# A change to a kernel

A Trainium2 kernel in raw Bass. Each change is traced through the code before it is run; then its result is given, and at the end why.

## The inputs

From the reference program:

~~~python
kernel_name = 'mk_flamingo_gated_d1_seqx_r8_04e664'
~~~

The reference program's inputs, by name, type and shape:

~~~text
x: float32 [32, 64, 512]
ctx_1024: float32 [32, 64, 128]
g_xattn: float32 [1]
g_ffn: float32 [1]
L0_xattn_Wq: float32 [64, 64]
L0_xattn_Wk: float32 [64, 64]
L0_xattn_Wv: float32 [64, 64]
L0_xattn_Wskip: float32 [64, 64]
L0_ffn_A: float32 [64, 16, 512]
L0_ffn_B: float32 [64, 512, 16]
L0_ffn_Wr: float32 [64, 512]
~~~

## The kernel

This version passes the check below. Parts that the changes do not touch are left out, as marked.

~~~python
from contextlib import ExitStack
import concourse.bass as bass
from concourse import mybir
F32 = mybir.dt.float32
F32R = mybir.dt.float32r
ALU = mybir.AluOpType
ACT = mybir.ActivationFunctionType
AX_X = mybir.AxisListType.X
P = 128
EPS = 1e-5
REPLACED = -3.0e38
FFN_SCALING = 32.0 / 16
class Tile:
    def __init__(self, number, rounds=None):
        self.number, self.rounds = number, rounds
    def __add__(self, k):
        return Tile(self.number + k, self.rounds)
    @property
    def parity(self):
        return self.number % 2
    def count(self, per_tile, more=0):
        fixed = per_tile * self.number + more
        return fixed if self.rounds is None else self.rounds * (2 * per_tile) + fixed
    def pair_count(self, per_pair, more=0):
        fixed = per_pair * (self.number // 2) + more
        return fixed if self.rounds is None else self.rounds * per_pair + fixed
    def dma_count(self, more=0):
        return self.pair_count(16, 16 * more)
def after(engine, semaphore, value):
    if not isinstance(value, int) or value > 0:
        engine.wait_ge(semaphore, value)
def after_apart(engine, semaphore, value):
    after(engine, semaphore, value)
    engine.nop(nofuse=True)
def flamingo_block(nc, x, ctx, g_xattn, g_ffn, Wq, Wk, Wv, Wskip, A, B, Wr, out):
    batches, C, N = x.shape
    M = ctx.shape[2]
    K, RANK, D = A.shape
    TILES = batches * C // P
    NCH = N // P
    DCH = D // P
    KR = K * RANK
    KCH = KR // P
    RPC = P // K
    TOP = 8
    FIRST_FULL, LAST_FULL = 4, TILES - 2
    PREPARED = 2
    ROUNDS = (LAST_FULL - FIRST_FULL + 1) // 2
    x_t = x.rearrange("(t b) c n -> t (b c) n", b=2)
# ... lines 50 to 53 left out
    with ExitStack() as stack:
        def sb(name, shape, dt=F32):
            return stack.enter_context(nc.sbuf_tensor(name, shape, dt))
        def bank(name):
            return stack.enter_context(nc.psum_tensor(name, [P, 512], F32))
        def sem(name):
            return stack.enter_context(nc.semaphore(name))
# ... lines 61 to 68 left out
        ident = sb("ident", [P, P])
# ... lines 70 to 73 left out
        ws_bd = sb("ws_bd", [P, P])
        ws_hi = sb("ws_hi", [P, P], F32R)
        ws_lo = sb("ws_lo", [P, P], F32R)
        wr_t = sb("wr_t", [P, DCH, K])
        a_hi = sb("a_hi", [P, DCH, KR], F32R)
        a_lo = sb("a_lo", [P, DCH, KR], F32R)
        b_hi = sb("b_hi", [P, KCH, D], F32R)
        b_lo = sb("b_lo", [P, KCH, D], F32R)
        minus_half = sb("minus_half", [P, 1])
# ... lines 83 to 102 left out
        x1_held = [sb(f"x1_held{u}", [P, N]) for u in range(2)]
        stats2 = sb("stats2", [P, 6])
        mean_var2 = sb("mean_var2", [P, 2])
        rstd2 = sb("rstd2", [P, 2])
        xf = sb("xf", [P, N])
        xft = sb("xft", [P, NCH, P])
        xft_hi = sb("xft_hi", [P, NCH, 2 * P], F32R)
        xft_lo = sb("xft_lo", [P, NCH, 2 * P], F32R)
        scores = sb("scores", [P, K])
# ... lines 112 to 118 left out
        gate_rec = sb("gate_rec", [P, 1])
        gates = sb("gates", [P, 2, K])
        gates_t = sb("gates_t", [P, 2 * P])
        hg = sb("hg", [P, 2, 4 * P])
        hgt_hi = sb("hgt_hi", [P, KCH, 2 * P], F32R)
        hgt_lo = sb("hgt_lo", [P, KCH, 2 * P], F32R)
        result = [sb(f"result{u}", [P, N]) for u in range(2)]
        ps_e = [bank("ps_e0"), bank("ps_e1")]
        ps_pt = bank("ps_pt")
        ps_yx = bank("ps_yx")
        ps_gv = bank("ps_gv")
        ps_h = [bank("ps_h0"), bank("ps_h1")]
        ps_out = bank("ps_out")
        ps_result = [ps_h[0], ps_out]
        ps_scores = [ps_out, ps_h[1]]
        ps_gates = [ps_h[1], ps_out]
        v_blocks = "p (q c) -> p q c"
        qk_in = sem("qk_in")
        g_in = sem("g_in")
# ... lines 138 to 147 left out
        zeroed = sem("zeroed")
        qk_t = sem("qk_t")
        vs_t = sem("vs_t")
        wr_transposed = sem("wr_transposed")
        a_t = sem("a_t")
        qk_ready = sem("qk_ready")
        wv_ready = sem("wv_ready")
        ws_ready = sem("ws_ready")
        wr_t_made = sem("wr_t_made")
        a_hi_made = sem("a_hi_made")
        a_lo_made = sem("a_lo_made")
        b_hi_made = sem("b_hi_made")
        b_lo_made = sem("b_lo_made")
# ... lines 161 to 165 left out
        xf_turned = sem("xf_turned")
        scores_made = sem("scores_made")
        gates_turned = sem("gates_turned")
        h_made = sem("h_made")
        out_made = sem("out_made")
# ... lines 171 to 175 left out
        xft_hi_made = sem("xft_hi_made")
        gate_exp_made = sem("gate_exp_made")
        hgt_hi_made = sem("hgt_hi_made")
        held = sem("held")
        ln1_step = sem("ln1_step")
        xn_made = sem("xn_made")
        g_lo_made = sem("g_lo_made")
# ... lines 183 to 186 left out
        x1_made = sem("x1_made")
        ln2_step = sem("ln2_step")
        xf_made = sem("xf_made")
        xft_made = sem("xft_made")
        xft_lo_made = sem("xft_lo_made")
        top_step = sem("top_step")
        gates_t_made = sem("gates_t_made")
        hg_made = sem("hg_made")
        hgt_lo_made = sem("hgt_lo_made")
        result_made = sem("result_made")
        rstd1_step = sem("rstd1_step")
        xn_lo_made = sem("xn_lo_made")
        norm_made = sem("norm_made")
        rstd2_step = sem("rstd2_step")
        def stages(number):
            return (PREPARED <= number + 1 < TILES,) + tuple(0 <= number - back < TILES for back in range(4))
        def steps(engine, step):
# ... lines 204 to 208 left out
            for i in range(FIRST_FULL + 2 * ROUNDS, TILES + 3):
                step(Tile(i), *stages(i))
        def is_step(i, number):
            return i.rounds is None and i.number == number
        a_banks = [ps_h[1], ps_out, ps_h[0]]
        A_GROUPS = 2 * DCH
        b_view = b_raw[:].rearrange("p c (d j r) -> p c j d r", j=KCH, r=RPC)
        def a_group(g):
            return g % DCH, g // DCH
# ... lines 218 to 240 left out
            def step(i, prep, attend, route, second, third):
                o = i + -3
                if attend and (i.rounds is not None or i.number + 2 < TILES):
                    after(sp, v_made, i.count(1, 1))
                    t2 = (i + 2).count(1)
                    sp.dma_start(ct[i.parity][:], ctx_t[t2]).then_inc(ctx_in[i.parity], 16)
                if third:
                    after(sp, result_made, o.count(1, 1))
                    sp.dma_start(out_t[o.count(1)], result[o.parity][:]).then_inc(stored, 16)
                if attend and (i.rounds is not None or i.number + 2 < TILES):
                    after(sp, x1_made, i.count(1, 1))
                    sp.dma_start(xt[i.parity][:], x_t[t2]).then_inc(x_in[i.parity], 16)
# ... lines 253 to 261 left out
            def split_b(c):
                pool.wait_ge(b_hi_made, c + 1)
                nc.gpsimd.tensor_tensor(b_lo[:, :, c * P:(c + 1) * P], b_view[:, c, :, :, 0],
                                        b_hi[:, :, c * P:(c + 1) * P].bitcast(F32), ALU.subtract).then_inc(b_lo_made, 1)
# ... lines 266 to 270 left out
            def split_xn(p):
                after(pool, xn_hi_made, p.count(1, 1))
                nc.gpsimd.tensor_tensor(xn_lo[p.parity][:], xn[:], xn_hi[p.parity][:].bitcast(F32), ALU.subtract).then_inc(xn_lo_made, 1)
# ... lines 274 to 299 left out
        def _(act):
# ... lines 301 to 304 left out
            def split_a(groups):
                for g in groups:
                    c, half = a_group(g)
                    col = half * 512
                    act.wait_ge(a_t, g + 1)
                    nc.scalar.activation(a_hi[:, c, col:col + 512], a_banks[g % 3][:], ACT.Copy).then_inc(a_hi_made, 1)
            def split_b(c):
                act.wait_ge(b_in[c], 16 * RPC)
                nc.scalar.activation(b_hi[:, :, c * P:(c + 1) * P], b_view[:, c, :, :, 0], ACT.Copy).then_inc(b_hi_made, 1)
            def split_xn(p):
                after(act, xn_made, p.count(1, 1))
                nc.scalar.activation(xn_hi[p.parity][:], xn[:], ACT.Copy).then_inc(xn_hi_made, 1)
            def split_g(p, bank):
                after(act, g_made, p.count(1, 1))
                for b in range(2):
                    g = nc.scalar.activation(g_hi[p.parity][b * C:(b + 1) * C, b, :], bank[b * C:(b + 1) * C, 0:M], ACT.Copy)
                g.then_inc(g_hi_made, 1)
            def split_v(p, bank):
                after(act, v_made, p.count(1, 1))
                nc.scalar.activation(v_hi[p.parity][:].rearrange(v_blocks, c=C)[:, ::3, :],
                                     bank[:, P:2 * P].rearrange(v_blocks, c=C), ACT.Copy).then_inc(v_hi_made, 1)
            act.wait_ge(zeroed, 8)
            split_xn(Tile(0))
            split_g(Tile(0), ps_gv)
            split_g(Tile(1), ps_h[1])
            split_v(Tile(0), ps_out)
            act.wait_ge(wr_transposed, 1)
            nc.scalar.activation(wr_t[:], ps_pt[:, 0:DCH * K].rearrange("p (c k) -> p c k", c=DCH), ACT.Copy).then_inc(wr_t_made, 1)
            split_xn(Tile(1))
            split_v(Tile(1), ps_h[0])
            def step(i, prep, attend, route, second, third):
                f, t, pair = i + -1, i + -2, i + (-2 - i.parity)
                def exps(s):
                    after(act, max_made, i.count(2, s + 1))
                    after(act, norm_made, i.count(2, s - 1))
                    for q in range(4):
                        e = nc.scalar.activation(prob[:, s, q], ps_e[s][:, q * M:(q + 1) * M], ACT.Exp,
                                                 bias=minus_max[:, s, q:q + 1], accum_out=prob_sum[:, s, q:q + 1])
                    e.then_inc(exp_made, 1)
                def high_hg(g):
                    after(act, hg_made, pair.pair_count(4, g + 1))
                    if g == 0:
                        after(act, out_made, pair.count(1))
                    nc.scalar.activation(hgt_hi[:, 2 * g:2 * g + 2, :].rearrange("p j t -> p (j t)"), hg[:, g % 2, :],
                                         ACT.Copy).then_inc(hgt_hi_made, 1)
                def pt_half(s):
                    after(act, pt_made, i.count(2, s + 1))
                    nc.scalar.activation(pt_hi[:, :, s * 256:(s + 1) * 256], ps_pt[:].rearrange("p (b n) -> p b n", b=2), ACT.Copy).then_inc(pt_hi_made, 1)
                def high_xft():
                    after(act, xft_made, f.count(1, 1))
                    after(act, h_made, f.pair_count(4))
                    nc.scalar.activation(xft_hi[:, :, f.parity * P:(f.parity + 1) * P], xft[:], ACT.Copy).then_inc(xft_hi_made, 1)
                odd = i.parity == 1
                if attend:
                    exps(0)
                if odd and third:
                    high_hg(2)
                if route and not odd:
                    high_xft()
                if attend:
                    exps(1)
# ... lines 366 to 371 left out
                if second:
                    after(act, x1_made, t.count(1, 1))
                    after(act, result_made, (i + -4).count(1, 1))
                    nc.scalar.activation(x1_held[i.parity][:], x1[i.parity][:], ACT.Copy).then_inc(held, 1)
                if odd and third:
                    high_hg(3)
                if attend:
                    pt_half(0)
                if route and odd:
                    high_xft()
                if is_step(i, 0):
                    split_a(range(0, 2))
                if route:
# ... lines 385 to 394 left out
                if is_step(i, 1):
                    split_b(2)
                    split_b(3)
                if not odd and second:
                    high_hg(0)
                    high_hg(1)
            steps(act, step)
        @block.vector
        def _(dve):
# ... lines 404 to 411 left out
            def split_a(groups):
                for g in groups:
                    c, half = a_group(g)
                    col = half * 512
                    dve.wait_ge(a_hi_made, g + 1)
                    nc.vector.tensor_tensor(a_lo[:, c, col:col + 512], a_banks[g % 3][:],
                                            a_hi[:, c, col:col + 512].bitcast(F32), ALU.subtract).then_inc(a_lo_made, 1)
            def split_g(p, bank):
                for b in range(2):
                    own = slice(b * C, (b + 1) * C)
                    g = nc.vector.tensor_tensor(g_lo[p.parity][own, b, :], bank[own, 0:M], g_hi[p.parity][own, b, :].bitcast(F32), ALU.subtract)
                g.then_inc(g_lo_made, 1)
            def split_v(p, bank):
                nc.vector.tensor_tensor(v_lo[p.parity][:].rearrange(v_blocks, c=C)[:, ::3, :], bank[:, P:2 * P].rearrange(v_blocks, c=C),
                                        v_hi[p.parity][:].bitcast(F32).rearrange(v_blocks, c=C)[:, ::3, :], ALU.subtract).then_inc(v_lo_made, 1)
            def statistics(p):
                after(dve, x_in[p.parity], p.dma_count(1))
                nc.vector.bn_stats(stats1[:], xt[p.parity][:]).then_inc(ln1_step, 1)
                after_apart(dve, ln1_step, p.count(2, 1))
                nc.vector.bn_aggr(mean_var1[:], stats1[:]).then_inc(ln1_step, 1)
            def normalize(p):
                after(dve, rstd1_step, p.count(2, 2))
                after(dve, ln1_step, p.count(2, 2))
                after(dve, xn_lo_made, p.count(1))
                nc.vector.tensor_scalar(xn[:], xt[p.parity][:], mean_var1[:, 0:1], rstd1[:, 0:1], ALU.subtract, ALU.mult).then_inc(xn_made, 1)
# ... lines 437 to 453 left out
            for b in range(2):
                own = slice(b * C, (b + 1) * C)
                nc.vector.tensor_scalar(ws_bd[own, own], ps_e[1][own, C:2 * C], tanh_g[own, 0:1], None, ALU.mult).then_inc(ws_ready, 1)
            statistics(Tile(1))
            dve.wait_ge(g_hi_made, 2)
            split_g(Tile(1), ps_h[1])
            normalize(Tile(1))
            dve.wait_ge(ws_ready, 2)
            nc.vector.tensor_copy(ws_hi[:], ws_bd[:]).then_inc(ws_ready, 1)
            dve.wait_ge(ws_ready, 3)
            nc.vector.tensor_tensor(ws_lo[:], ws_bd[:], ws_hi[:].bitcast(F32), ALU.subtract).then_inc(ws_ready, 1)
            def rest_of_setup():
                dve.wait_ge(v_hi_made, 1)
                split_v(Tile(0), ps_out)
                dve.wait_ge(v_hi_made, 2)
                split_v(Tile(1), ps_h[0])
            def step(i, prep, attend, route, second, third):
                p, f, o = i + 1, i + -1, i + -3
                pair = i + (-2 - i.parity)
                def multiply(g):
                    after(dve, h_made, pair.pair_count(4, g + 1))
                    after(dve, hgt_lo_made, pair.pair_count(4, g - 1))
                    if g == 0:
                        dve.wait_ge(gates_t_made, pair.count(1, 2))
                    nc.vector.tensor_tensor(hg[:, g % 2, :].rearrange("p (j t) -> p j t", j=2),
                                            ps_h[g % 2][:].rearrange("p (j t) -> p j t", j=2),
                                            gates_t[:].unsqueeze(1).to_broadcast([P, 2, 2 * P]), ALU.mult).then_inc(hg_made, 1)
                def low_hg(g):
                    after(dve, hgt_hi_made, pair.pair_count(4, g + 1))
                    if g == 0:
                        after(dve, out_made, pair.count(1))
                    nc.vector.tensor_tensor(hgt_lo[:, 2 * g:2 * g + 2, :].rearrange("p j t -> p (j t)"), hg[:, g % 2, :],
                                            hgt_hi[:, 2 * g:2 * g + 2, :].rearrange("p j t -> p (j t)").bitcast(F32),
                                            ALU.subtract).then_inc(hgt_lo_made, 1)
                def largest(s):
                    after(dve, e_made, i.count(2, s + 1))
                    nc.vector.tensor_reduce(minus_max[:, s, :], ps_e[s][:].rearrange("p (q m) -> p q m", q=4),
                                            axis=AX_X, op=ALU.max, negate=True).then_inc(max_made, 1)
                def reciprocals(s):
                    after(dve, exp_made, i.count(2, s + 1))
                    nc.vector.reciprocal(prob_rec[:, s, :], prob_sum[:, s, :]).then_inc(rec_made, 1)
                def pt_half(s):
                    after(dve, pt_hi_made, i.count(2, s + 1))
                    half = slice(s * 256, (s + 1) * 256)
                    nc.vector.tensor_tensor(pt_lo[:, :, half], ps_pt[:].rearrange("p (b n) -> p b n", b=2),
                                            pt_hi[:, :, half].bitcast(F32), ALU.subtract).then_inc(pt_lo_made, 1)
                def normalize_x1():
                    after(dve, rstd2_step, f.count(2, 2))
                    after(dve, ln2_step, f.count(2, 2))
                    nc.vector.tensor_scalar(xf[:], x1[f.parity][:], mean_var2[:, 0:1], rstd2[:, 0:1], ALU.subtract, ALU.mult).then_inc(xf_made, 1)
                def copy_xft():
                    after(dve, xf_turned, f.count(1, 1))
                    after(dve, scores_made, f.count(1))
                    after(dve, xft_lo_made, f.count(1))
                    nc.vector.tensor_copy(xft[:].rearrange("p c t -> p (c t)"), ps_yx[:]).then_inc(xft_made, 1)
                def low_xft():
                    after(dve, xft_hi_made, f.count(1, 1))
                    after(dve, h_made, f.pair_count(4))
                    own = slice(f.parity * P, (f.parity + 1) * P)
                    nc.vector.tensor_tensor(xft_lo[:, :, own], xft[:], xft_hi[:, :, own].bitcast(F32), ALU.subtract).then_inc(xft_lo_made, 1)
                def finish():
                    after(dve, out_made, o.count(1, 1))
                    after(dve, held, o.count(1, 1))
                    after(dve, stored, o.count(16))
                    nc.vector.tensor_tensor(result[o.parity][:], ps_result[o.parity][:], x1_held[o.parity][:], ALU.add).then_inc(result_made, 1)
                def top_scores():
                    after(dve, scores_made, f.count(1, 1))
                    nc.vector.tensor_copy(scores[:], ps_scores[f.parity][:, 0:K]).then_inc(top_step, 1)
                    after_apart(dve, top_step, f.count(9, 1))
                    nc.vector.max(top16[:, 0:TOP], scores[:]).then_inc(top_step, 1)
                    after_apart(dve, top_step, f.count(9, 2))
                    nc.vector.match_replace(scores_less8[:], top16[:, 0:TOP], scores[:], REPLACED).then_inc(top_step, 1)
                    after_apart(dve, top_step, f.count(9, 3))
                    nc.vector.max(top16[:, TOP:2 * TOP], scores_less8[:]).then_inc(top_step, 1)
                    nc.vector.tensor_scalar(minus_top[:], top16[:, 0:1], -1.0, None, ALU.mult).then_inc(top_step, 1)
                    after_apart(dve, top_step, f.count(9, 5))
                    nc.vector.match_replace(scores_less16[:], top16[:, TOP:2 * TOP], scores_less8[:], REPLACED).then_inc(top_step, 1)
# ... lines 531 to 547 left out
                    multiply(2)
                if attend:
                    largest(1)
                if route:
                    copy_xft()
                if is_step(i, 0):
                    rest_of_setup()
                if attend:
                    reciprocals(0)
                if odd and third:
                    low_hg(2)
                if is_step(i, 1):
                    split_a(range(6, A_GROUPS))
                if prep:
                    after(dve, v_hi_made, p.count(1, 1))
                    split_g(p, ps_gv)
                    split_v(p, ps_gv)
                    statistics(p)
                if route and not odd:
                    low_xft()
                if attend:
                    reciprocals(1)
                if odd and third:
                    multiply(3)
                if not odd and third:
                    finish()
                if route:
                    top_scores()
                if odd and third:
                    low_hg(3)
                if attend:
                    pt_half(0)
                if route and odd:
                    low_xft()
                if is_step(i, 0):
                    split_a(range(0, 2))
                if route:
                    make_gates()
                if prep:
                    normalize(p)
                if attend:
                    pt_half(1)
                if is_step(i, 0):
                    split_a(range(2, 5))
                if odd and third:
                    finish()
                if route:
                    after(dve, gates_turned, f.count(1, 1))
                    nc.vector.tensor_copy(gates_t[:, f.parity * P:(f.parity + 1) * P], ps_gates[f.parity][:, 0:P]).then_inc(gates_t_made, 1)
                if not odd and second:
                    multiply(0)
                    multiply(1)
# ... lines 600 to 614 left out
        def _(pe):
# ... lines 616 to 632 left out
            def g_product(p, bank):
                after(pe, ctx_in[p.parity], p.dma_count(1))
                nc.tensor.matmul(bank[:, 0:M], qk_bd[:], ct[p.parity][:], start=True, stop=True).then_inc(g_made, 1)
            def v_product(p, bank):
                nc.tensor.matmul(bank[:, P:2 * P], ct[p.parity][:], wv_bd[:], start=True, stop=True).then_inc(v_made, 1)
            pe.wait_ge(qk_ready, 2)
            g_product(Tile(0), ps_gv)
            g_product(Tile(1), ps_h[1])
            pe.wait_ge(wv_ready, 2)
            v_product(Tile(0), ps_out)
            pe.wait_ge(wr_in, 16)
            for c in range(DCH):
                w = nc.tensor.transpose(ps_pt[:, c * K:(c + 1) * K], wr[:, c * P:(c + 1) * P], ident[0:K, 0:K])
            w.then_inc(wr_transposed, 1)
            v_product(Tile(1), ps_h[0])
            pe.wait_ge(zeroed, 11)
            pe.wait_ge(ws_ready, 2)
            def split_product(dst, hi_l, lo_l, hi_r, lo_r, start, stop):
                nc.tensor.matmul(dst, hi_l, hi_r, start=start, stop=False)
                nc.tensor.matmul(dst, hi_l, lo_r, start=False, stop=False)
                return nc.tensor.matmul(dst, lo_l, hi_r, start=False, stop=stop)
            def step(i, prep, attend, route, second, third):
# ... lines 655 to 672 left out
                def xf_transposes():
                    after(pe, xf_made, f.count(1, 1))
                    for c in range(NCH):
                        w = nc.tensor.transpose(ps_yx[:, c * P:(c + 1) * P], xf[:, c * P:(c + 1) * P], ident[:])
                    w.then_inc(xf_turned, 1)
                def score_product():
                    after(pe, xft_made, f.count(1, 1))
                    after(pe, gates_t_made, f.count(1))
                    for c in range(DCH):
                        w = nc.tensor.matmul(ps_scores[f.parity][:, 0:K], xft[:, c], wr_t[:, c], start=c == 0, stop=c == DCH - 1)
                    w.then_inc(scores_made, 1)
                def gate_transpose():
                    after(pe, top_step, f.count(9, 9))
                    if odd and third:
                        after(pe, hg_made, pair.pair_count(4, 4))
                    if not odd:
                        after(pe, result_made, (i + -3).count(1, 1))
                    nc.tensor.transpose(ps_gates[f.parity][:, 0:P], gates[:].rearrange("p r k -> p (r k)"), ident[:]).then_inc(gates_turned, 1)
                def hidden(g):
                    if g == 0:
                        after(pe, xft_lo_made, pair.count(1, 2))
                        after(pe, result_made, pair.count(1, -1))
                    if g == 1:
                        after(pe, top_step, pair.count(9, 10))
                    if g >= 2:
                        after(pe, hg_made, pair.pair_count(4, g - 1))
                    for n in range(2):
                        rows = slice((2 * g + n) * P, (2 * g + n + 1) * P)
                        for c in range(DCH):
                            w = split_product(ps_h[g % 2][:, n * 2 * P:(n + 1) * 2 * P], a_hi[:, c, rows], a_lo[:, c, rows],
                                              xft_hi[:, c], xft_lo[:, c], c == 0, c == DCH - 1)
                    w.then_inc(h_made, 1)
                def out_quarter(pair, n):
                    t, half = n // 2, n % 2
                    after(pe, hgt_lo_made, pair.pair_count(4, 2 * half + 2))
                    if n == 0:
                        after(pe, hg_made, pair.pair_count(4, 3))
                    if n == 2 and route:
                        after(pe, top_step, f.count(9, 1))
                    own = slice(t * P, (t + 1) * P)
                    for j in range(4 * half, 4 * half + 4):
                        w = split_product(ps_result[t][:], hgt_hi[:, j, own], hgt_lo[:, j, own], b_hi[:, j], b_lo[:, j], j == 0, j == KCH - 1)
                    if half == 1:
                        w.then_inc(out_made, 1)
                def large_product(n):
                    if not odd and second:
                        hidden(n)
                    if odd and third:
                        out_quarter(pair, n)
                odd = i.parity == 1
                if attend:
                    after(pe, xn_lo_made, i.count(1, 1))
                    after(pe, g_lo_made, i.count(1, 1))
                    energies(0)
# ... lines 727 to 732 left out
                    after(pe, v_lo_made, p.count(1))
                    g_product(p, ps_gv)
                    v_product(p, ps_gv)
                if is_step(i, 3):
                    pe.wait_ge(b_lo_made, DCH)
                if third:
                    if odd:
                        hidden(3)
                    elif second:
                        out_quarter(pair + -2, 3)
                if route:
                    if is_step(i, 1):
                        pe.wait_ge(a_lo_made, A_GROUPS)
                    score_product()
                if is_step(i, 0):
                    pe.wait_ge(wr_t_made, 1)
                if attend:
                    prob_transposes(0)
                if is_step(i, 0):
                    pe.wait_ge(v_lo_made, 2)
                    a_transposes(range(0, 2))
# ... lines 754 to 758 left out
                    pe.wait_ge(ws_ready, 4)
                large_product(1)
                if route:
                    gate_transpose()
                if attend:
                    after(pe, xft_made, i.count(1))
                    split_product(ps_yx[:], ws_hi[:], ws_lo[:], xn_hi[u][:], xn_lo[u][:], True, False)
                    after(pe, v_lo_made, i.count(1, 1))
                    after(pe, pt_lo_made, i.count(2, 2))
# ... lines 768 to 777 left out
INPUTS = ["x", "ctx_1024", "g_xattn", "g_ffn", "L0_xattn_Wq", "L0_xattn_Wk", "L0_xattn_Wv", "L0_xattn_Wskip",
          "L0_ffn_A", "L0_ffn_B", "L0_ffn_Wr"]
def kernel(**inputs):
# ... lines 781 to 785 left out
    for name in INPUTS:
        a = np.ascontiguousarray(inputs[name])
        arrays[f"in_{name}"] = a
        args.append(nc.dram_tensor(f"in_{name}", a.shape, mybir.dt.from_np(a.dtype), kind="ExternalInput").ap())
    out = nc.dram_tensor("out_x", arrays["in_x"].shape, F32, kind="ExternalOutput").ap()
# ... lines 791 to 794 left out
~~~

## The check

Each version is built for the chip and then run in the instruction-level simulator with its race detector on. The run must end, and the outputs must be finite and agree with the reference within bounds. A version can fail by a data race, a semaphore race, a deadlock, NaN or inf, wrong values, a read of memory that it has not written, or a refusal by the build. The simulator fills memory that was never written with NaN and refuses most reads of bytes that still belong to an earlier tile. The race detector takes semaphore waits and drains, with what follows from them, as order. Queue order serves between TensorE's matmuls and transposes, except in the row-tile case below; on another engine it does not order a compute instruction's write after an earlier compute instruction's read, whatever the distance. It also counts as data races, when nothing orders them, two engines on one PSUM bank and 32-partition quadrant, reads included; two matmuls from different row tiles of one tiling mode into one bank and quadrant; and two Pool instructions in which different Q7 cores both read or both write the same 16 partitions, the cores being counted from each operand's start partition. A wait on an engine's compute instruction covers its earlier compute instructions. Most reads of SBUF or PSUM bytes last written under another tensor's name are refused, padding included.

## Change 1, to the kernel above

~~~diff
--- before.py
+++ after.py
@@ -43,6 +43,8 @@
     KCH = KR // P
     RPC = P // K
     TOP = 8
+    FIRST_ROWS = 2 * P
+    GROUPS = 3
     FIRST_FULL, LAST_FULL = 4, TILES - 2
     PREPARED = 2
     ROUNDS = (LAST_FULL - FIRST_FULL + 1) // 2
@@ -74,9 +76,8 @@
         ws_bd = sb("ws_bd", [P, P])
         ws_hi = sb("ws_hi", [P, P], F32R)
         ws_lo = sb("ws_lo", [P, P], F32R)
-        wr_t = sb("wr_t", [P, DCH, K])
-        a_hi = sb("a_hi", [P, DCH, KR], F32R)
-        a_lo = sb("a_lo", [P, DCH, KR], F32R)
+        a_hi = sb("a_hi", [P, DCH, K + KR], F32R)
+        a_lo = sb("a_lo", [P, DCH, K + KR], F32R)
         b_hi = sb("b_hi", [P, KCH, D], F32R)
         b_lo = sb("b_lo", [P, KCH, D], F32R)
         minus_half = sb("minus_half", [P, 1])
@@ -105,7 +106,6 @@
         mean_var2 = sb("mean_var2", [P, 2])
         rstd2 = sb("rstd2", [P, 2])
         xf = sb("xf", [P, N])
-        xft = sb("xft", [P, NCH, P])
         xft_hi = sb("xft_hi", [P, NCH, 2 * P], F32R)
         xft_lo = sb("xft_lo", [P, NCH, 2 * P], F32R)
         scores = sb("scores", [P, K])
@@ -119,6 +119,7 @@
         gate_rec = sb("gate_rec", [P, 1])
         gates = sb("gates", [P, 2, K])
         gates_t = sb("gates_t", [P, 2 * P])
+        hg_first = sb("hg_first", [P, FIRST_ROWS])
         hg = sb("hg", [P, 2, 4 * P])
         hgt_hi = sb("hgt_hi", [P, KCH, 2 * P], F32R)
         hgt_lo = sb("hgt_lo", [P, KCH, 2 * P], F32R)
@@ -127,11 +128,10 @@
         ps_pt = bank("ps_pt")
         ps_yx = bank("ps_yx")
         ps_gv = bank("ps_gv")
-        ps_h = [bank("ps_h0"), bank("ps_h1")]
+        ps_s = bank("ps_s")
+        ps_h0 = bank("ps_h0")
         ps_out = bank("ps_out")
-        ps_result = [ps_h[0], ps_out]
-        ps_scores = [ps_out, ps_h[1]]
-        ps_gates = [ps_h[1], ps_out]
+        ps_h = [ps_h0, ps_out, ps_h0]
         v_blocks = "p (q c) -> p q c"
         qk_in = sem("qk_in")
         g_in = sem("g_in")
@@ -148,12 +148,13 @@
         zeroed = sem("zeroed")
         qk_t = sem("qk_t")
         vs_t = sem("vs_t")
-        wr_transposed = sem("wr_transposed")
+        wr_t = sem("wr_t")
         a_t = sem("a_t")
         qk_ready = sem("qk_ready")
         wv_ready = sem("wv_ready")
         ws_ready = sem("ws_ready")
-        wr_t_made = sem("wr_t_made")
+        wr_hi_made = sem("wr_hi_made")
+        wr_lo_made = sem("wr_lo_made")
         a_hi_made = sem("a_hi_made")
         a_lo_made = sem("a_lo_made")
         b_hi_made = sem("b_hi_made")
@@ -176,6 +177,8 @@
         xft_hi_made = sem("xft_hi_made")
         gate_exp_made = sem("gate_exp_made")
         hgt_hi_made = sem("hgt_hi_made")
+        first_hi_made = sem("first_hi_made")
+        gates_t_made = sem("gates_t_made")
         held = sem("held")
         ln1_step = sem("ln1_step")
         xn_made = sem("xn_made")
@@ -187,12 +190,12 @@
         x1_made = sem("x1_made")
         ln2_step = sem("ln2_step")
         xf_made = sem("xf_made")
-        xft_made = sem("xft_made")
         xft_lo_made = sem("xft_lo_made")
         top_step = sem("top_step")
-        gates_t_made = sem("gates_t_made")
+        hg_first_made = sem("hg_first_made")
         hg_made = sem("hg_made")
         hgt_lo_made = sem("hgt_lo_made")
+        first_lo_made = sem("first_lo_made")
         result_made = sem("result_made")
         rstd1_step = sem("rstd1_step")
         xn_lo_made = sem("xn_lo_made")
@@ -210,7 +213,7 @@
                 step(Tile(i), *stages(i))
         def is_step(i, number):
             return i.rounds is None and i.number == number
-        a_banks = [ps_h[1], ps_out, ps_h[0]]
+        a_banks = [ps_s, ps_out, ps_h0]
         A_GROUPS = 2 * DCH
         b_view = b_raw[:].rearrange("p c (d j r) -> p c j d r", j=KCH, r=RPC)
         def a_group(g):
@@ -305,7 +308,7 @@
             def split_a(groups):
                 for g in groups:
                     c, half = a_group(g)
-                    col = half * 512
+                    col = K + half * 512
                     act.wait_ge(a_t, g + 1)
                     nc.scalar.activation(a_hi[:, c, col:col + 512], a_banks[g % 3][:], ACT.Copy).then_inc(a_hi_made, 1)
             def split_b(c):
@@ -326,12 +329,12 @@
             act.wait_ge(zeroed, 8)
             split_xn(Tile(0))
             split_g(Tile(0), ps_gv)
-            split_g(Tile(1), ps_h[1])
+            split_g(Tile(1), ps_s)
             split_v(Tile(0), ps_out)
-            act.wait_ge(wr_transposed, 1)
-            nc.scalar.activation(wr_t[:], ps_pt[:, 0:DCH * K].rearrange("p (c k) -> p c k", c=DCH), ACT.Copy).then_inc(wr_t_made, 1)
+            act.wait_ge(wr_t, 1)
+            nc.scalar.activation(a_hi[:, :, 0:K], ps_pt[:, 0:DCH * K].rearrange("p (c k) -> p c k", c=DCH), ACT.Copy).then_inc(wr_hi_made, 1)
             split_xn(Tile(1))
-            split_v(Tile(1), ps_h[0])
+            split_v(Tile(1), ps_h0)
             def step(i, prep, attend, route, second, third):
                 f, t, pair = i + -1, i + -2, i + (-2 - i.parity)
                 def exps(s):
@@ -342,24 +345,32 @@
                                                  bias=minus_max[:, s, q:q + 1], accum_out=prob_sum[:, s, q:q + 1])
                     e.then_inc(exp_made, 1)
                 def high_hg(g):
-                    after(act, hg_made, pair.pair_count(4, g + 1))
+                    after(act, hg_made, pair.pair_count(GROUPS, g + 1))
                     if g == 0:
                         after(act, out_made, pair.count(1))
-                    nc.scalar.activation(hgt_hi[:, 2 * g:2 * g + 2, :].rearrange("p j t -> p (j t)"), hg[:, g % 2, :],
+                    nc.scalar.activation(hgt_hi[:, 2 * g + 2:2 * g + 4, :].rearrange("p j t -> p (j t)"), hg[:, g % 2, :],
                                          ACT.Copy).then_inc(hgt_hi_made, 1)
                 def pt_half(s):
                     after(act, pt_made, i.count(2, s + 1))
                     nc.scalar.activation(pt_hi[:, :, s * 256:(s + 1) * 256], ps_pt[:].rearrange("p (b n) -> p b n", b=2), ACT.Copy).then_inc(pt_hi_made, 1)
                 def high_xft():
-                    after(act, xft_made, f.count(1, 1))
-                    after(act, h_made, f.pair_count(4))
-                    nc.scalar.activation(xft_hi[:, :, f.parity * P:(f.parity + 1) * P], xft[:], ACT.Copy).then_inc(xft_hi_made, 1)
+                    after(act, xf_turned, f.count(1, 1))
+                    after(act, h_made, f.pair_count(GROUPS))
+                    nc.scalar.activation(xft_hi[:, :, f.parity * P:(f.parity + 1) * P],
+                                         ps_yx[:].rearrange("p (c t) -> p c t", c=NCH), ACT.Copy).then_inc(xft_hi_made, 1)
+                def high_first():
+                    after(act, gates_turned, f.count(1, 1))
+                    after(act, hg_made, f.pair_count(GROUPS))
+                    nc.scalar.activation(gates_t[:, f.parity * P:(f.parity + 1) * P], ps_s[:, 0:P], ACT.Copy).then_inc(gates_t_made, 1)
+                    after(act, out_made, f.count(1, -1))
+                    nc.scalar.activation(hgt_hi[:, 0:2, f.parity * P:(f.parity + 1) * P],
+                                         ps_s[:, P:3 * P].rearrange("p (j t) -> p j t", j=2), ACT.Copy).then_inc(first_hi_made, 1)
                 odd = i.parity == 1
                 if attend:
                     exps(0)
                 if odd and third:
                     high_hg(2)
-                if route and not odd:
+                if route:
                     high_xft()
                 if attend:
                     exps(1)
@@ -373,12 +384,8 @@
                     after(act, x1_made, t.count(1, 1))
                     after(act, result_made, (i + -4).count(1, 1))
                     nc.scalar.activation(x1_held[i.parity][:], x1[i.parity][:], ACT.Copy).then_inc(held, 1)
-                if odd and third:
-                    high_hg(3)
                 if attend:
                     pt_half(0)
-                if route and odd:
-                    high_xft()
                 if is_step(i, 0):
                     split_a(range(0, 2))
                 if route:
@@ -395,6 +402,8 @@
                 if is_step(i, 1):
                     split_b(2)
                     split_b(3)
+                if route:
+                    high_first()
                 if not odd and second:
                     high_hg(0)
                     high_hg(1)
@@ -412,7 +421,7 @@
             def split_a(groups):
                 for g in groups:
                     c, half = a_group(g)
-                    col = half * 512
+                    col = K + half * 512
                     dve.wait_ge(a_hi_made, g + 1)
                     nc.vector.tensor_tensor(a_lo[:, c, col:col + 512], a_banks[g % 3][:],
                                             a_hi[:, c, col:col + 512].bitcast(F32), ALU.subtract).then_inc(a_lo_made, 1)
@@ -456,7 +465,7 @@
                 nc.vector.tensor_scalar(ws_bd[own, own], ps_e[1][own, C:2 * C], tanh_g[own, 0:1], None, ALU.mult).then_inc(ws_ready, 1)
             statistics(Tile(1))
             dve.wait_ge(g_hi_made, 2)
-            split_g(Tile(1), ps_h[1])
+            split_g(Tile(1), ps_s)
             normalize(Tile(1))
             dve.wait_ge(ws_ready, 2)
             nc.vector.tensor_copy(ws_hi[:], ws_bd[:]).then_inc(ws_ready, 1)
@@ -465,25 +474,28 @@
             def rest_of_setup():
                 dve.wait_ge(v_hi_made, 1)
                 split_v(Tile(0), ps_out)
+                dve.wait_ge(wr_hi_made, 1)
+                nc.vector.tensor_tensor(a_lo[:, :, 0:K], ps_pt[:, 0:DCH * K].rearrange("p (c k) -> p c k", c=DCH),
+                                        a_hi[:, :, 0:K].bitcast(F32), ALU.subtract).then_inc(wr_lo_made, 1)
                 dve.wait_ge(v_hi_made, 2)
-                split_v(Tile(1), ps_h[0])
+                split_v(Tile(1), ps_h0)
             def step(i, prep, attend, route, second, third):
                 p, f, o = i + 1, i + -1, i + -3
                 pair = i + (-2 - i.parity)
                 def multiply(g):
-                    after(dve, h_made, pair.pair_count(4, g + 1))
-                    after(dve, hgt_lo_made, pair.pair_count(4, g - 1))
+                    after(dve, h_made, pair.pair_count(GROUPS, g + 1))
+                    after(dve, hgt_lo_made, pair.pair_count(GROUPS, max(g - 1, 0)))
                     if g == 0:
                         dve.wait_ge(gates_t_made, pair.count(1, 2))
                     nc.vector.tensor_tensor(hg[:, g % 2, :].rearrange("p (j t) -> p j t", j=2),
-                                            ps_h[g % 2][:].rearrange("p (j t) -> p j t", j=2),
+                                            ps_h[g][:].rearrange("p (j t) -> p j t", j=2),
                                             gates_t[:].unsqueeze(1).to_broadcast([P, 2, 2 * P]), ALU.mult).then_inc(hg_made, 1)
                 def low_hg(g):
-                    after(dve, hgt_hi_made, pair.pair_count(4, g + 1))
+                    after(dve, hgt_hi_made, pair.pair_count(GROUPS, g + 1))
                     if g == 0:
                         after(dve, out_made, pair.count(1))
-                    nc.vector.tensor_tensor(hgt_lo[:, 2 * g:2 * g + 2, :].rearrange("p j t -> p (j t)"), hg[:, g % 2, :],
-                                            hgt_hi[:, 2 * g:2 * g + 2, :].rearrange("p j t -> p (j t)").bitcast(F32),
+                    nc.vector.tensor_tensor(hgt_lo[:, 2 * g + 2:2 * g + 4, :].rearrange("p j t -> p (j t)"), hg[:, g % 2, :],
+                                            hgt_hi[:, 2 * g + 2:2 * g + 4, :].rearrange("p j t -> p (j t)").bitcast(F32),
                                             ALU.subtract).then_inc(hgt_lo_made, 1)
                 def largest(s):
                     after(dve, e_made, i.count(2, s + 1))
@@ -501,24 +513,29 @@
                     after(dve, rstd2_step, f.count(2, 2))
                     after(dve, ln2_step, f.count(2, 2))
                     nc.vector.tensor_scalar(xf[:], x1[f.parity][:], mean_var2[:, 0:1], rstd2[:, 0:1], ALU.subtract, ALU.mult).then_inc(xf_made, 1)
-                def copy_xft():
-                    after(dve, xf_turned, f.count(1, 1))
-                    after(dve, scores_made, f.count(1))
-                    after(dve, xft_lo_made, f.count(1))
-                    nc.vector.tensor_copy(xft[:].rearrange("p c t -> p (c t)"), ps_yx[:]).then_inc(xft_made, 1)
                 def low_xft():
                     after(dve, xft_hi_made, f.count(1, 1))
-                    after(dve, h_made, f.pair_count(4))
                     own = slice(f.parity * P, (f.parity + 1) * P)
-                    nc.vector.tensor_tensor(xft_lo[:, :, own], xft[:], xft_hi[:, :, own].bitcast(F32), ALU.subtract).then_inc(xft_lo_made, 1)
+                    nc.vector.tensor_tensor(xft_lo[:, :, own], ps_yx[:].rearrange("p (c t) -> p c t", c=NCH),
+                                            xft_hi[:, :, own].bitcast(F32), ALU.subtract).then_inc(xft_lo_made, 1)
+                def multiply_first():
+                    after(dve, top_step, f.count(9, 9))
+                    nc.vector.tensor_tensor(hg_first[:].rearrange("p (r k) -> p r k", k=K),
+                                            ps_s[:, K:K + FIRST_ROWS].rearrange("p (r k) -> p r k", k=K),
+                                            gates[:, 0:1, :].to_broadcast([P, FIRST_ROWS // K, K]), ALU.mult).then_inc(hg_first_made, 1)
+                def low_first():
+                    after(dve, first_hi_made, f.count(1, 1))
+                    own = slice(f.parity * P, (f.parity + 1) * P)
+                    nc.vector.tensor_tensor(hgt_lo[:, 0:2, own], ps_s[:, P:3 * P].rearrange("p (j t) -> p j t", j=2),
+                                            hgt_hi[:, 0:2, own].bitcast(F32), ALU.subtract).then_inc(first_lo_made, 1)
                 def finish():
                     after(dve, out_made, o.count(1, 1))
                     after(dve, held, o.count(1, 1))
                     after(dve, stored, o.count(16))
-                    nc.vector.tensor_tensor(result[o.parity][:], ps_result[o.parity][:], x1_held[o.parity][:], ALU.add).then_inc(result_made, 1)
+                    nc.vector.tensor_tensor(result[o.parity][:], ps_out[:], x1_held[o.parity][:], ALU.add).then_inc(result_made, 1)
                 def top_scores():
                     after(dve, scores_made, f.count(1, 1))
-                    nc.vector.tensor_copy(scores[:], ps_scores[f.parity][:, 0:K]).then_inc(top_step, 1)
+                    nc.vector.tensor_copy(scores[:], ps_s[:, 0:K]).then_inc(top_step, 1)
                     after_apart(dve, top_step, f.count(9, 1))
                     nc.vector.max(top16[:, 0:TOP], scores[:]).then_inc(top_step, 1)
                     after_apart(dve, top_step, f.count(9, 2))
@@ -548,14 +565,14 @@
                     multiply(2)
                 if attend:
                     largest(1)
-                if route:
-                    copy_xft()
                 if is_step(i, 0):
                     rest_of_setup()
                 if attend:
                     reciprocals(0)
                 if odd and third:
                     low_hg(2)
+                if route:
+                    low_xft()
                 if is_step(i, 1):
                     split_a(range(6, A_GROUPS))
                 if prep:
@@ -563,26 +580,19 @@
                     split_g(p, ps_gv)
                     split_v(p, ps_gv)
                     statistics(p)
-                if route and not odd:
-                    low_xft()
                 if attend:
                     reciprocals(1)
-                if odd and third:
-                    multiply(3)
                 if not odd and third:
                     finish()
                 if route:
                     top_scores()
-                if odd and third:
-                    low_hg(3)
                 if attend:
                     pt_half(0)
-                if route and odd:
-                    low_xft()
                 if is_step(i, 0):
                     split_a(range(0, 2))
                 if route:
                     make_gates()
+                    multiply_first()
                 if prep:
                     normalize(p)
                 if attend:
@@ -592,8 +602,7 @@
                 if odd and third:
                     finish()
                 if route:
-                    after(dve, gates_turned, f.count(1, 1))
-                    nc.vector.tensor_copy(gates_t[:, f.parity * P:(f.parity + 1) * P], ps_gates[f.parity][:, 0:P]).then_inc(gates_t_made, 1)
+                    low_first()
                 if not odd and second:
                     multiply(0)
                     multiply(1)
@@ -637,14 +646,14 @@
                 nc.tensor.matmul(bank[:, P:2 * P], ct[p.parity][:], wv_bd[:], start=True, stop=True).then_inc(v_made, 1)
             pe.wait_ge(qk_ready, 2)
             g_product(Tile(0), ps_gv)
-            g_product(Tile(1), ps_h[1])
+            g_product(Tile(1), ps_s)
             pe.wait_ge(wv_ready, 2)
             v_product(Tile(0), ps_out)
             pe.wait_ge(wr_in, 16)
             for c in range(DCH):
                 w = nc.tensor.transpose(ps_pt[:, c * K:(c + 1) * K], wr[:, c * P:(c + 1) * P], ident[0:K, 0:K])
-            w.then_inc(wr_transposed, 1)
-            v_product(Tile(1), ps_h[0])
+            w.then_inc(wr_t, 1)
+            v_product(Tile(1), ps_h0)
             pe.wait_ge(zeroed, 11)
             pe.wait_ge(ws_ready, 2)
             def split_product(dst, hi_l, lo_l, hi_r, lo_r, start, stop):
@@ -676,50 +685,53 @@
                         w = nc.tensor.transpose(ps_yx[:, c * P:(c + 1) * P], xf[:, c * P:(c + 1) * P], ident[:])
                     w.then_inc(xf_turned, 1)
                 def score_product():
-                    after(pe, xft_made, f.count(1, 1))
-                    after(pe, gates_t_made, f.count(1))
+                    after(pe, first_lo_made, f.count(1))
                     for c in range(DCH):
-                        w = nc.tensor.matmul(ps_scores[f.parity][:, 0:K], xft[:, c], wr_t[:, c], start=c == 0, stop=c == DCH - 1)
+                        nc.tensor.matmul(ps_s[:, 0:K + FIRST_ROWS], xft_hi[:, c, turned], a_hi[:, c, 0:K + FIRST_ROWS], start=c == 0, stop=False)
+                        nc.tensor.matmul(ps_s[:, 0:K + FIRST_ROWS], xft_hi[:, c, turned], a_lo[:, c, 0:K + FIRST_ROWS], start=False, stop=False)
+                    after(pe, xft_lo_made, f.count(1, 1))
+                    for c in range(DCH):
+                        w = nc.tensor.matmul(ps_s[:, 0:K + FIRST_ROWS], xft_lo[:, c, turned], a_hi[:, c, 0:K + FIRST_ROWS], start=False, stop=c == DCH - 1)
                     w.then_inc(scores_made, 1)
-                def gate_transpose():
-                    after(pe, top_step, f.count(9, 9))
-                    if odd and third:
-                        after(pe, hg_made, pair.pair_count(4, 4))
-                    if not odd:
-                        after(pe, result_made, (i + -3).count(1, 1))
-                    nc.tensor.transpose(ps_gates[f.parity][:, 0:P], gates[:].rearrange("p r k -> p (r k)"), ident[:]).then_inc(gates_turned, 1)
+                def gate_transposes():
+                    after(pe, hg_first_made, f.count(1, 1))
+                    nc.tensor.transpose(ps_s[:, 0:P], gates[:].rearrange("p r k -> p (r k)"), ident[:])
+                    for j in range(FIRST_ROWS // P):
+                        w = nc.tensor.transpose(ps_s[:, (j + 1) * P:(j + 2) * P], hg_first[:, j * P:(j + 1) * P], ident[:])
+                    w.then_inc(gates_turned, 1)
                 def hidden(g):
-                    if g == 0:
-                        after(pe, xft_lo_made, pair.count(1, 2))
-                        after(pe, result_made, pair.count(1, -1))
                     if g == 1:
-                        after(pe, top_step, pair.count(9, 10))
-                    if g >= 2:
-                        after(pe, hg_made, pair.pair_count(4, g - 1))
+                        after(pe, result_made, pair.count(1))
+                    else:
+                        after(pe, hg_made, pair.pair_count(GROUPS, g // 2))
                     for n in range(2):
-                        rows = slice((2 * g + n) * P, (2 * g + n + 1) * P)
+                        first = K + FIRST_ROWS + (2 * g + n) * P
                         for c in range(DCH):
-                            w = split_product(ps_h[g % 2][:, n * 2 * P:(n + 1) * 2 * P], a_hi[:, c, rows], a_lo[:, c, rows],
+                            w = split_product(ps_h[g][:, n * 2 * P:(n + 1) * 2 * P], a_hi[:, c, first:first + P], a_lo[:, c, first:first + P],
                                               xft_hi[:, c], xft_lo[:, c], c == 0, c == DCH - 1)
                     w.then_inc(h_made, 1)
                 def out_quarter(pair, n):
                     t, half = n // 2, n % 2
-                    after(pe, hgt_lo_made, pair.pair_count(4, 2 * half + 2))
                     if n == 0:
-                        after(pe, hg_made, pair.pair_count(4, 3))
-                    if n == 2 and route:
-                        after(pe, top_step, f.count(9, 1))
+                        after(pe, first_lo_made, pair.count(1, 2))
+                        after(pe, hgt_lo_made, pair.pair_count(GROUPS, 1))
+                        after(pe, hg_made, pair.pair_count(GROUPS, 2))
+                    if n == 1:
+                        after(pe, hgt_lo_made, pair.pair_count(GROUPS, 3))
+                    if n == 2:
+                        after(pe, result_made, pair.count(1, 1))
                     own = slice(t * P, (t + 1) * P)
                     for j in range(4 * half, 4 * half + 4):
-                        w = split_product(ps_result[t][:], hgt_hi[:, j, own], hgt_lo[:, j, own], b_hi[:, j], b_lo[:, j], j == 0, j == KCH - 1)
+                        w = split_product(ps_out[:], hgt_hi[:, j, own], hgt_lo[:, j, own], b_hi[:, j], b_lo[:, j], j == 0, j == KCH - 1)
                     if half == 1:
                         w.then_inc(out_made, 1)
                 def large_product(n):
                     if not odd and second:
                         hidden(n)
-                    if odd and third:
-                        out_quarter(pair, n)
+                    if odd and third and n != 1:
+                        out_quarter(pair, 1 + n // 2)
                 odd = i.parity == 1
+                turned = slice(f.parity * P, (f.parity + 1) * P)
                 if attend:
                     after(pe, xn_lo_made, i.count(1, 1))
                     after(pe, g_lo_made, i.count(1, 1))
@@ -733,20 +745,22 @@
                     after(pe, v_lo_made, p.count(1))
                     g_product(p, ps_gv)
                     v_product(p, ps_gv)
-                if is_step(i, 3):
-                    pe.wait_ge(b_lo_made, DCH)
                 if third:
+                    if is_step(i, 3):
+                        pe.wait_ge(b_lo_made, DCH)
                     if odd:
-                        hidden(3)
+                        out_quarter(pair, 0)
                     elif second:
                         out_quarter(pair + -2, 3)
                 if route:
                     if is_step(i, 1):
+                        pe.wait_ge(wr_lo_made, 1)
                         pe.wait_ge(a_lo_made, A_GROUPS)
+                    after(pe, xft_hi_made, f.count(1, 1))
                     score_product()
-                if is_step(i, 0):
-                    pe.wait_ge(wr_t_made, 1)
-                if attend:
+                if attend:
+                    if is_step(i, 0):
+                        pe.wait_ge(wr_lo_made, 1)
                     prob_transposes(0)
                 if is_step(i, 0):
                     pe.wait_ge(v_lo_made, 2)
@@ -759,9 +773,9 @@
                     pe.wait_ge(ws_ready, 4)
                 large_product(1)
                 if route:
-                    gate_transpose()
-                if attend:
-                    after(pe, xft_made, i.count(1))
+                    gate_transposes()
+                if attend:
+                    after(pe, xft_lo_made, i.count(1))
                     split_product(ps_yx[:], ws_hi[:], ws_lo[:], xn_hi[u][:], xn_lo[u][:], True, False)
                     after(pe, v_lo_made, i.count(1, 1))
                     after(pe, pt_lo_made, i.count(2, 2))
~~~

### Trace

1. The hunks in order.
 - Constants: `FIRST_ROWS` = 256 and `GROUPS` = 3 are added.
 - SBUF: `wr_t` and `xft` go, `a_hi`/`a_lo` gain K columns, `hg_first` is new.
 - PSUM: `ps_s` is new; `ps_h = [ps_h0, ps_out, ps_h0]`; `ps_scores`, `ps_gates` and `ps_result` go.
 - Semaphores: `wr_t`, `wr_hi_made`, `wr_lo_made`, `first_hi_made`, `hg_first_made` and `first_lo_made` arrive, `xft_made` and two router ones go, and `gates_t_made` moves to ScalarE.
 - Setup: `a_banks`, column offsets and tile 1's banks change; the router is split into hi and lo.
 - ScalarE: `high_xft` reads `ps_yx`, `high_first` is new, `high_hg(3)` goes, chunk indices shift by 2.
 - VectorE: `copy_xft` and the gate copy go; `multiply_first` and `low_first` come; `low_xft` reads PSUM; `finish` reads `ps_out`.
 - TensorE: wider split scores, three gate transposes, three hidden groups, output quarters moved, waits changed.

2. Shapes. `gates` as [P, 2, K] fills 128 transposed columns, so K = 64; halves of 512 give KR = 1024, KCH = 8, RPC = 2, and DCH = NCH = 4. The score output is 64 + 256 = 320 fp32 columns, within the 512 of one bank. Hidden group g starts at column 320 + 256g; g = 2, n = 1 ends at 320 + 768 = 1088 = K + KR. Chunks 0,1 come from the first product and 2..7 from `2 * g + 2:2 * g + 4`, so all eight are written. The banks number 2 + 1 + 1 + 1 + 1 + 1 + 1 = 8. SBUF per partition: −1 KiB (`wr_t`), −2 KiB (`xft`), +2 KiB (a pair), +1 KiB (`hg_first`), net zero.

3. Layout of the first rows. Transposed `gates` has row r*64 + k, so 256 A columns are four ranks of 64 experts. `multiply_first` views `ps_s[:, 64:320]` as 4 × 64 and multiplies by `gates[:, 0:1, :]` broadcast to [P, 4, 64]; transposes at columns 128 and 256 make chunks 0 and 1. The operands are one PSUM and one SBUF tensor, legal on VectorE by the Trainium skill's PSUM page. How `make_gates` fills its two copies is left out and unchanged.

4. Can two engines meet on `ps_s`? The scores wait `first_lo_made` >= f, then `scores_made` = f+1 releases the VectorE copy. `multiply_first` waits top_step 9f+9 and posts `hg_first_made`. TensorE transposes after f+1 and posts `gates_turned`. ScalarE reads twice and posts `first_hi_made`, then `low_first` reads and posts `first_lo_made`. For f = 0 the setup uses of the bank have ended by `a_lo_made` = 8. It is a single ring; no bank meeting.

5. `ps_yx`. `xf_turned` → `high_xft` → `xft_hi_made` → `low_xft` → `xft_lo_made`, and the next TensorE write waits `xft_lo_made, i.count(1)` = f+1. At i = 0 nothing is routed and the wait is skipped. Dropping `copy_xft` also dropped VectorE's direct wait on `xf_turned`, which protected `xf`; `xft_hi_made` is posted after `xf_turned`, so the cover stays.

6. Is `xft_lo` still protected without its `h_made` wait? `high_xft` waits `f.pair_count(3)`: for f = 4, 6, meaning both previous pairs are read; `low_xft` waits on it. TensorE's earlier score reads precede those hidden products. Protected by transitivity.

7. Does `hidden(0)` lack `xft_lo_made`? At even i its pair is i−2, i−1. In the same step `score_product` for f = i−1 has already waited `xft_lo_made` = i. At i = TILES the route stage is still live (f = TILES−1), so the order holds in the last pair too.

8. `ps_h0`: `hidden(0)` waits for all 3 `hg_made` of earlier pairs, `hidden(2)` for +1, which is `multiply(0)`. `ps_out`: `hidden(1)` waits `result_made` = pair, so tile pair−1 has been added. Quarter 0 waits `hg_made` +2, after `multiply(1)` read the bank. Quarters 0 and 1 accumulate; `out_made` lets `finish` read; quarter 2 starts with `result_made` pair+1. Between quarters of one group only other banks get `start=True`, so no bits are cleared under an open sum.

9. Mapping of quarters: odd n = 0 gives 1, n = 2 gives 1 + 1 = 2, quarter 0 runs in the early place, and quarter 3 in the next even step. The last pair's quarter 3 and the place of `large_product(2)` lie in left-out lines, unaltered by the diff.

10. Does quarter 2 deadlock on `finish`? For i = 5: pair = 2. TensorE does quarter 0, scores, quarter 1 (`out_made` = 3), then gate transposes. VectorE reaches odd `finish` after `multiply_first`, `normalize` and `pt_half(1)`; these need scores and the second probability transposes, not quarter 2 and not `low_first`. In the visible order no cycle appears. At i = 6, quarter 3 precedes the scores and even `finish` precedes `top_scores`, so `hidden(1)` with `result_made` >= 4 is met.

11. Quarter 0 in step 5 wants `first_lo_made` 4 and `hgt_lo_made` 3·1+1: the former is posted at the end of step 4, and the latter must precede `multiply(2)`, which itself waits on +1. Quarter 1 wants +3, `low_hg(2)`, which stands before `low_xft` on VectorE and needs ScalarE's `high_hg(2)`, placed before `high_xft`. Neither needs later TensorE work.

12. ScalarE's new waits. `high_first` at f = 4 (step 5): `hg_made` >= 6 needs `multiply(2)` of pair 2, early in step 5; `out_made` >= 3 is quarter 1. At f = 5 (step 6): `out_made` >= 4 is quarter 3 of step 6. The write into parity p overwrites tile f−2's columns, and f−1 completed outputs include f−2. TensorE had waited `first_lo_made` for that tile, so VectorE's earlier reads are ordered as well. `gates_t` is safe by the three multiplies.

13. Reuse of `hg`: `multiply(1)` uses `max(g - 1, 0)` = 0, so all three groups of the previous pair are lowered; `multiply(2)` waits +1, the group that shares slot 0. `multiply(0)` needs slot 0 freed by the earlier group 2, which the count includes. `hg_first` and `gates` are rewritten only after `low_first`, whose wait implies `gates_turned` and hence both readers.

14. Setup. `ps_pt` is read by ScalarE into `a_hi[:, :, 0:64]`, then by VectorE after `wr_hi_made`, and `prob_transposes(0)` at step 0 waits `wr_lo_made`. `rest_of_setup` needs only setup posts from ScalarE. Group 0 of A enters `ps_s` after `v_lo_made` = 2, which follows VectorE's `split_g(Tile(1), ps_s)`. Score reads of a columns 0..319 wait `wr_lo_made` and all 8 groups. All bytes are written first, under those names.

15. Step 1 ordering: `low_xft` now stands before `split_a(range(6, A_GROUPS))` and waits on ScalarE's `high_xft`, which stands after `exps(0)`. The old `copy_xft` already waited `xf_turned` there, so only the ScalarE copy is added; `exps(0)` needs `largest(0)`, earlier. `a_transposes` is left out.

16. Values: scores now use three F32R products instead of one fp32 product. The residual left out is lo × lo, the same treatment as the hidden product. Near-ties in the top 16 could flip, but the printed lines give no sign of a large effect.

17. Weighing: no certain fault is found. The riskiest access is quarter 2 overwriting `ps_out` while tile 0's result is due; it is closed by `after(pe, result_made, pair.count(1, 1))`. Remaining risk lies in left-out lines and in score rounding. The forecast is a pass.

Verdict before the run: it passes the check (chance of passing: 86 in 100).

### Result

The version passed the check.

## Why change 1 passed

A near version failed with a data race:

~~~text
PsumBankConflict: PSUM bank conflict (core 0): DVE READ(ps_s) and the earlier Activation READ(ps_s) both use PSUM bank 5, partitions 0-31, and nothing orders them: the earlier instruction is Activation instruction #51 and engine DVE is only synchronized with Activation instructions through #48.
Prior Instruction I-416 : ACT Activation wait:S[gates_turned]>=1 out=[dt.float32r@hgt_hi_set:[[2048, 128], [256, 2], [1, 128]]] in=[dt.float32@ps_s_set+128:[[512, 128], [1, 256]], 0, 1, 0] func=ActivationFunctionType.Copy  update:S[first_hi_made]++1
[cut]
~~~

From that version to this one:

~~~diff
--- before.py
+++ after.py
@@ -179,4 +179,5 @@
         hgt_hi_made = sem("hgt_hi_made")
         first_hi_made = sem("first_hi_made")
+        gates_t_made = sem("gates_t_made")
         held = sem("held")
         ln1_step = sem("ln1_step")
@@ -192,5 +193,4 @@
         xft_lo_made = sem("xft_lo_made")
         top_step = sem("top_step")
-        gates_t_made = sem("gates_t_made")
         hg_first_made = sem("hg_first_made")
         hg_made = sem("hg_made")
@@ -361,4 +361,6 @@
                 def high_first():
                     after(act, gates_turned, f.count(1, 1))
+                    after(act, hg_made, f.pair_count(GROUPS))
+                    nc.scalar.activation(gates_t[:, f.parity * P:(f.parity + 1) * P], ps_s[:, 0:P], ACT.Copy).then_inc(gates_t_made, 1)
                     after(act, out_made, f.count(1, -1))
                     nc.scalar.activation(hgt_hi[:, 0:2, f.parity * P:(f.parity + 1) * P],
@@ -601,6 +603,4 @@
                     finish()
                 if route:
-                    after(dve, gates_turned, f.count(1, 1))
-                    nc.vector.tensor_copy(gates_t[:, f.parity * P:(f.parity + 1) * P], ps_s[:, 0:P]).then_inc(gates_t_made, 1)
                     low_first()
                 if not odd and second:
~~~

Once `gates_turned` is posted, both ScalarE and VectorE want data from `ps_s`: the turned gates in columns 0 to 127 and the turned first product in 128 to 383. In this version only ScalarE reads at that point. `high_first` waits `gates_turned`, copies `ps_s[:, 0:P]` into `gates_t`, copies `ps_s[:, P:3 * P]` into `hgt_hi`, then posts `first_hi_made`. VectorE comes back to the bank only in `low_first`, behind `after(dve, first_hi_made, f.count(1, 1))`. The next scores wait `first_lo_made`, which closes the ring.

In the near version VectorE made the `gates_t` copy itself, after the same `gates_turned`. The message shows ScalarE's read I-416, `wait:S[gates_turned]>=1`, writing `hgt_hi`, and an unordered VectorE read of `ps_s` in bank 5, partitions 0-31. The VectorE instruction is cut off, but is likely that copy, since `low_first` waits for I-416's own increment.

The deciding rule is the check's: two engines on one bank and 32-partition quadrant race, reads included. The Trainium skill's PSUM page says such read pairs also collide on the chip (this kernel not run there). The moved copy brings its own guard for the multiplies' earlier reads of `gates_t`: `after(act, hg_made, f.pair_count(GROUPS))`.

The trace in hindsight. The forecast was right. Step 4 decided it: "ScalarE reads twice and posts `first_hi_made`, then `low_first` reads" is the order that the near version lacked, and step 12 recounted the moved copy's `hg_made` guard correctly as 6 for tile 4. Step 17 named the overwrite of `ps_out` as the riskiest access, while the near run points at `ps_s`.

Steps 8, 9, 10 and 15 rested partly on left-out lines: the place of the large products, the second probability transposes and `largest(0)`. The pass settles for the simulator their doubts about a cycle, and step 16's doubt about near-ties in the scores for the tested inputs.

To carry over. When several results are packed into one PSUM bank and a single semaphore announces them, list every engine that waits on it and check that the readers on different engines are ordered among themselves, because two reads of one bank and quadrant count too.
